# A change to a kernel

A Trainium2 kernel in Tile. Each change is traced through the code before it is run; then its result is given, and at the end why.

## The inputs

The reference program's inputs, by name, type and shape:

~~~text
L0_attn_a_x: float32 [4, 512, 128]
L0_attn_a_q_w: float32 [16, 64, 128]
L0_attn_a_q_b: float32 [16, 1, 64]
L0_attn_a_k_w: float32 [16, 64, 128]
L0_attn_a_k_b: float32 [16, 1, 64]
L0_attn_a_v_w: float32 [16, 64, 128]
L0_attn_a_v_b: float32 [16, 1, 64]
L0_attn_a_l_w: float32 [128, 1024]
L0_attn_a_l_b: float32 [1, 128]
L0_attn_b_w_attn: float32 [384, 128]
L0_attn_b_w_proj: float32 [128, 128]
L0_ffn_Wr: float32 [128, 16]
L0_ffn_Wg: float32 [16, 128, 64]
L0_ffn_Wu: float32 [16, 128, 64]
L0_ffn_Wd: float32 [16, 64, 128]
L0_ffn_Sg: float32 [128, 128]
L0_ffn_Su: float32 [128, 128]
L0_ffn_Sd: float32 [128, 128]
L1_attn_a_slope_rate: float32 [8, 1, 1]
L1_attn_a_qkvu_w: float32 [512, 128]
L1_attn_a_qkvu_b: float32 [512]
L1_attn_a_out_w: float32 [128, 128]
L1_attn_a_out_b: float32 [128]
L1_attn_a_theta: float32 [8, 1, 16]
L1_attn_b_w_norm_in: float32 [128]
L1_attn_b_w_norm_out: float32 [128]
L1_attn_b_router_w1: float32 [128, 64]
L1_attn_b_router_w2: float32 [64, 3]
L1_attn_b_router_b2: float32 [3]
L1_attn_b_ttt_w1: float32 [128, 32]
L1_attn_b_ttt_b1: float32 [32]
L1_attn_b_ttt_w2: float32 [32, 32]
L1_attn_b_ttt_b2: float32 [32]
L1_attn_b_lambdas: float32 [8]
L1_attn_b_slr_wq1: float32 [128, 32]
L1_attn_b_slr_wq2: float32 [128, 32]
L1_attn_b_slr_wk1: float32 [128, 32]
L1_attn_b_slr_wk2: float32 [128, 32]
L1_attn_b_slr_wv: float32 [128, 32]
L1_attn_b_slr_wo: float32 [32, 128]
L1_attn_b_slr_lam: float32 []
L1_attn_b_landmarks: float32 [64, 128]
L1_attn_b_mix_w: float32 [256, 128]
L1_attn_b_bus_compress: float32 [128, 128]
L1_attn_b_bus_expand: float32 [128, 128]
L1_attn_b_bus_publish: float32 [128, 128]
L1_ffn_W1: float32 [512, 128]
L1_ffn_b1: float32 [512]
L1_ffn_W2: float32 [128, 512]
L1_ffn_b2: float32 [128]
L2_attn_a_Wq: float32 [128, 128]
L2_attn_a_bq: float32 [128]
L2_attn_a_Wk: float32 [128, 128]
L2_attn_a_bk: float32 [128]
L2_attn_a_Wv: float32 [128, 128]
L2_attn_a_bv: float32 [128]
L2_attn_a_Wo: float32 [128, 128]
L2_attn_a_bo: float32 [128]
L2_attn_a_beta: float32 [1]
L2_attn_b_in_proj_w: float32 [512, 128]
L2_attn_b_conv_w: float32 [256, 4]
L2_attn_b_conv_b: float32 [256]
L2_attn_b_x_proj_w: float32 [96, 256]
L2_attn_b_dt_proj_w: float32 [256, 64]
L2_attn_b_dt_proj_b: float32 [256]
L2_attn_b_A_log: float32 [256, 16]
L2_attn_b_D: float32 [256]
L2_attn_b_out_proj_w: float32 [128, 256]
L2_ffn_gate_w: float32 [8, 128]
L2_ffn_gate_b: float32 [8]
L2_ffn_w1: float32 [8, 128, 176]
L2_ffn_b1: float32 [8, 176]
L2_ffn_w3: float32 [8, 128, 176]
L2_ffn_b3: float32 [8, 176]
L2_ffn_w2: float32 [8, 176, 128]
L2_ffn_b2: float32 [8, 128]
L2_ffn_sw1: float32 [128, 176]
L2_ffn_sb1: float32 [176]
L2_ffn_sw3: float32 [128, 176]
L2_ffn_sb3: float32 [176]
L2_ffn_sw2: float32 [176, 128]
L2_ffn_sb2: float32 [128]
L3_attn_a_qkv_w: float32 [128, 384]
L3_attn_a_qkv_b: float32 [384]
L3_attn_a_out_w: float32 [128, 128]
L3_attn_a_out_b: float32 [128]
L3_attn_b_in_proj_w: float32 [128, 512]
L3_attn_b_conv_w: float32 [256, 1, 4]
L3_attn_b_conv_b: float32 [256]
L3_attn_b_x_proj_w: float32 [256, 96]
L3_attn_b_dt_proj_w: float32 [64, 256]
L3_attn_b_dt_proj_b: float32 [256]
L3_attn_b_A_log: float32 [256, 16]
L3_attn_b_D_param: float32 [256]
L3_attn_b_out_proj_w: float32 [256, 128]
L3_ffn_wf: float32 [128, 128]
L3_ffn_uf: float32 [128, 128]
L3_ffn_bf: float32 [128]
L3_ffn_wi: float32 [128, 128]
L3_ffn_ui: float32 [128, 128]
L3_ffn_bi: float32 [128]
L3_ffn_wc: float32 [128, 128]
L3_ffn_uc: float32 [128, 128]
L3_ffn_bc: float32 [128]
L3_ffn_wo: float32 [128, 128]
L3_ffn_uo: float32 [128, 128]
L3_ffn_bo: float32 [128]
L3_ffn_in_c: float32 [128]
~~~

## The kernel

This version passes the check below. Parts that the changes do not touch are left out, as marked.

~~~python
from contextlib import ExitStack
import numpy as np
import concourse.bacc as bacc
import concourse.bass as bass
import concourse.tile as tile
from concourse import mybir
# ... lines 7 to 12 stand in the diff
PSUM = bass.MemoryType.PSUM
P = 128
B, S, D = 4, 512, 128
NT = B * S
NC = NT // P
CB = S // P
NEG = -1.0e30
FIRST = ("L0a", "L0f", "L0b")
SECOND = ("L1a", "L1f", "L1b")
LATE = ("L2a", "L2f", "L2b", "L3a", "L3f", "L3b")
class Pack:
    def __init__(self):
        self.groups = {}
        self.at = {}
# ... lines 27 to 34 left out
        self.at[name] = (group, off, a.shape)
    def row(self, name, a, part="rows"):
        a = np.asarray(a).reshape(-1)
        rows = self.rows[part]
        self.row_at[name] = (part, sum(x.size for x in rows), a.size)
        rows.append(a)
# ... lines 41 to 90 left out
    for n, at in (("q", 0), ("k", 128)):
# ... lines 92 to 98 left out
    for n, at in (("q", 0), ("k", 128)):
# ... lines 100 to 104 left out
    wide = np.arange(256)
    wide = np.where(wide % 32 < 16, wide // 32 * 16 + wide % 32, -1)
# ... lines 107 to 197 left out
class Plan:
    def __init__(self):
        self.todo = {}
    def at(self, n, f, *a):
        self.todo.setdefault(n, []).append((f, a))
    def run(self, n):
        for f, a in self.todo.pop(n, []):
            f(*a)
class Net:
    def __init__(self, ctx, tc, pk, dram):
        self.ctx, self.tc, self.nc, self.pk = ctx, tc, tc.nc, pk
        nc = self.nc
# ... lines 210 to 224 stand in the diff
        self.load(second, *SECOND)
        self.ident = cp.tile([P, P], F32, name="ident")
# ... lines 227 to 236 stand in the diff
            self.w[g] = pool.tile([P, a.shape[1]], F32, name="w_" + g)
            self.nc.sync.dma_start(self.w[g], a)
    def load_rows(self, pool, part):
        a = self.dram[part]
        self.rows[part] = pool.tile([P, a.shape[1]], F32, name=part)
        self.nc.sync.dma_start(self.rows[part], a.partition_broadcast(P))
    def load_late(self):
        if "L2a" not in self.w:
            late = self.ctx.enter_context(self.tc.tile_pool(name="late", bufs=1))
            self.load(late, *LATE)
            self.load_rows(late, "late")
    def W(self, name):
        g, off, (r, c) = self.pk.at[name]
        return self.w[g][:r, off : off + c]
    def row(self, name):
        part, off, n = self.pk.row_at[name]
        return self.rows[part][:, off : off + n]
    def mm(self, out, lhsT, rhs, start=True, stop=True, pin=False):
        i = self.nc.tensor.matmul(out, lhsT, rhs, start=start, stop=stop)
        if pin:
            self.tc.keep_in_program_order(i)
    def tr(self, out, in_, pin=True):
        i = self.nc.tensor.transpose(out, in_, self.ident)
# ... lines 260 to 297 stand in the diff
        iota = self.row("iota16")[:, :n].unsqueeze(1).to_broadcast(shape)
        cur = sp.tile(shape, F32, name="t2_cur")
        nc.vector.tensor_copy(cur, p)
        for _ in range(2):
            m = sp.tile([P, NC], F32, name="t2_m")
            c = sp.tile(shape, F32, name="t2_c")
            nc.vector.tensor_reduce(m, cur, AX.X, ALU.max)
            nc.vector.tensor_tensor(c, cur, m.unsqueeze(2).to_broadcast(shape), ALU.not_equal)
# ... lines 306 to 312 left out
    def softmax_tok(self, sp, logits, n):
        nc = self.nc
        shape = [P, NC, n]
# ... lines 316 to 322 left out
        nc.vector.reciprocal(z, z)
        nc.vector.tensor_tensor(e, e, z.unsqueeze(2).to_broadcast(shape), ALU.mult)
        return e
    def L0a(self):
        nc, tc = self.nc, self.tc
        LAG = 6
        with (
            tc.tile_pool(name="l0a_s", bufs=1) as sp,
# ... lines 331 to 337 stand in the diff
            v, q, k, z, es, vz, pc, ct = {}, {}, {}, {}, {}, {}, {}, {}
            def query(m):
                b, pr = divmod(m, 8)
                ps = pp.tile([P, S], F32, tag="mm", name="ps_q")
# ... lines 342 to 346 left out
                ps = pp.tile([P, S], F32, tag="mm", name="ps_k")
# ... lines 348 to 350 left out
            def value(b, c):
# ... lines 352 to 355 left out
                at = b * S + j * P
                ps = pp.tile([P, S], F32, tag="mm", name="ps_v")
                self.mm(ps, xT[:, at : at + P], vw[:, hs], pin=True)
                nc.vector.tensor_tensor(v[b][:, j, hs], ps, vb[:, hs], ALU.add)
            def scores(n):
# ... lines 361 to 370 left out
                for hh in range(2):
                    nc.scalar.activation(
# ... lines 373 to 375 left out
                        bias=mx[:, hh : hh + 1],
# ... lines 377 to 391 left out
                    pc[m] = pp.tile([P, S], F32, tag="ctx", name="ps_c")
# ... lines 393 to 407 left out
            def output(b, j):
                po = pp.tile([P, D], F32, tag="mm", name="ps_o")
                for pr in range(8):
                    self.mm(
                        po,
                        ct[8 * b + pr][:, j * P : j * P + P],
                        lw[:, pr * D : pr * D + D],
                        start=pr == 0,
                        stop=pr == 7,
                        pin=True,
# ... lines 418 to 424 stand in the diff
                value(0, c)
            for m in range(1, 8 * B):
# ... lines 427 to 432 stand in the diff
                if n < 32 * B:
                    scores(n)
# ... lines 435 to 444 stand in the diff
        )
        sel = sp.tile([P, n, wide], F32, name="sel")
        nc.vector.tensor_copy(sel, quarter[:, :n].unsqueeze(2).to_broadcast([P, n, wide]))
        sel = sel.rearrange("p e f -> p (e f)")
        cw = sp.tile([P, NC, 4, 32], F32, name="cw")
        nc.gpsimd.memset(cw, 0.0)
        nc.gpsimd.memset(cw[:, :, :, n : n + 1], 1.0)
        cwT = sp.tile([P, NT], F32, name="cwT")
        hc, po = {}, {}
        plan = Plan()
        def turn(b):
            tok = cw[:, CB * b : CB * b + CB].rearrange("p c r q -> p c (r q)")
            self.transposed(pp, "u", cwT[:, b * S : b * S + S], tok, pin=True)
        def weigh(b, k):
            m = min(4, weighed - 4 * k)
            ps = pp.tile([P, 4, S], F32, tag="c", name="ps_c", bufs=1)
            for r in range(m):
                at = (4 * k + r) * P
                rs = slice(32 * r, 32 * r + 32)
# ... lines 464 to 468 left out
        def output(b, k):
            if k == 0:
                po[b] = pp.tile([P, CB, D], F32, tag="mm", name="ps_o")
            for j in (2 * k, 2 * k + 1):
                for m in range(NH):
                    r = last if m == NH - 1 else P
                    self.mm(
                        po[b][:, j],
                        hc[b][:r, m, j * P : j * P + P],
                        w2[:r, m * D : m * D + D],
                        start=m == 0,
                        stop=bias is None and m == NH - 1,
                        pin=True,
                    )
                if bias is not None:
                    at = b * S + j * P
                    self.mm(po[b][:, j], cwT[: n + 1, at : at + P], bias, start=False, pin=True)
            if k == 1:
                self.add_to_x(b, po[b])
        for b in range(B):
            for k in range((weighed + 3) // 4):
                at = max(NH * b + min(4 * k + 4, weighed), LAG + 2 * k)
                plan.at(at, weigh, b, k)
# ... lines 492 to 503 stand in the diff
                    turn(b)
            plan.run(m)
    def L0f(self):
        nc, tc = self.nc, self.tc
        with (
            tc.tile_pool(name="l0f_s", bufs=1) as sp,
# ... lines 510 to 516 stand in the diff
                for c in range(NC):
                    self.mm(pl[:, c], xT[:, c * P : c * P + P], self.W("f0_wr"), pin=True)
                pr = self.softmax_tok(sp, pl, 16)
                t2 = self.top2(sp, pr, pr, 16)
                nc.vector.tensor_copy(
                    cw[:, :, :, 0:16], t2.unsqueeze(2).to_broadcast([P, NC, 4, 16])
                )
            def hidden(b, m, hc):
                xb, cs = xT[:, b * S : b * S + S], slice(m * P, m * P + P)
                pg = pp.tile([P, S], F32, tag="mm", name="ps_g")
                self.mm(pg, wg[:, cs], xb, pin=True)
                pu = pp.tile([P, S], F32, tag="u", name="ps_u")
                self.mm(pu, wu[:, cs], xb, pin=True)
# ... lines 530 to 536 stand in the diff
        NK, DROP = 448, S - 391
# ... lines 538 to 552 stand in the diff
            tri = sp.tile([P, P], F32, name="tri")
# ... lines 554 to 571 left out
            ):
                imp = pi.tile([P, S], F32, name="imp")
                steps = [(b, g, j) for b in range(B) for g in range(4) for j in (3, 2, 1, 0)]
                def weights(n):
# ... lines 576 to 579 left out
                    for t in range(2):
# ... lines 581 to 597 left out
                        for u in range(2):
                            nc.scalar.activation(
# ... lines 600 to 602 left out
                                bias=mx[:, u : u + 1],
# ... lines 604 to 620 left out
                last = None
                for n in range(64):
# ... lines 623 to 625 left out
                    last = now
# ... lines 627 to 631 left out
            vt = [sp.tile([P, CB, 16, 32], F32, name=f"v{n}") for n in range(2)]
# ... lines 633 to 654 left out
            with (
                tc.tile_pool(name="l0b_p2", bufs=3, space=PSUM) as pp,
                tc.tile_pool(name="l0b_p3", bufs=1, space=PSUM) as po_,
            ):
# ... lines 659 to 680 left out
                    pt = po_.tile([P, CB, P], F32, tag="mm", name="ps_t")
# ... lines 682 to 686 left out
                    pv = po_.tile([P, CB, 16, 8], F32, tag="mm", name="ps_v")
# ... lines 688 to 723 left out
                def divide(n, ot):
                    b, g, _ = split(n)
                    if g == 0:
                        o[b] = rp.tile([P, CB, 16, 8], F32, tag="o", name="o", bufs=2)
                    pt = po_.tile([P, CB, 4, 32], F32, tag="mm", name="ps_ot")
# ... lines 729 to 740 left out
                def turn(n, b):
                    oT = rp.tile([P, S], F32, tag="oT", name="oT", bufs=2)
                    self.transposed(
                        po_, "mm", oT, o[b].rearrange("p j h d -> p j (h d)"), pin=True
                    )
                    plan.at(n + LAG + 4, project, b, oT)
                def project(b, oT):
                    px = po_.tile([P, CB, D], F32, tag="mm", name="ps_x")
# ... lines 749 to 773 left out
        with self.tc.tile_pool(name="l1a_t", bufs=2) as tp:
# ... lines 775 to 792 left out
    def L1a(self):
        nc, tc = self.nc, self.tc
# ... lines 795 to 801 stand in the diff
            nc.gpsimd.affine_select(
# ... lines 803 to 823 left out
            nc.vector.tensor_tensor(sl, sl, head.unsqueeze(1).to_broadcast([P, 2, 4]), ALU.mult)
            past = sp.tile([P, 2], F32, name="past")
            nc.vector.tensor_reduce(past, sl, AX.X, ALU.add)
            rp = es.enter_context(tc.tile_pool(name="l1a_r", bufs=2))
            vt = [sp.tile([P, CB, 8, 32], F32, name=f"v{n}") for n in range(2)]
            wt = [sp.tile([P, 2, CB, 4, 32], F32, name=f"w{n}") for n in range(2)]
            for t in vt + wt:
                nc.gpsimd.memset(t, 0.0)
            vb = self.row("a1_vb").rearrange("p (h d) -> p h d", h=8)
# ... lines 833 to 838 stand in the diff
                        self.mm(ps, self.W(f"a1_{n}w")[:, g * P : g * P + P], xT[:, bs], pin=True)
                        t = rp.tile([P, S], F32, tag=n, name="qk", bufs=4)
                        nc.scalar.activation(t, ps, AF.Silu, bias=self.W(f"a1_{n}b")[:, g : g + 1])
                        nc.gpsimd.tensor_tensor(t, t, trig[g], ALU.mult)
                        qk[n, g, b] = t
                ps = pp.tile([P, CB, 8, 16], F32, tag="mm", name="ps_v")
# ... lines 845 to 855 left out
                    ps = pp.tile([P, S], F32, tag="mm", name="ps_u")
# ... lines 857 to 860 left out
            def others(b):
# ... lines 862 to 864 left out
                    ps = pp.tile([P, CB, P], F32, tag="mm", name="ps_tb")
# ... lines 866 to 868 left out
                ps = pp.tile([P, 2, CB, 4, 16], F32, tag="mm", name="ps_st")
# ... lines 870 to 874 left out
                st = rp.tile([P, 2, CB, 4, 16], F32, name="st")
# ... lines 876 to 942 left out
            def output(b):
                pm = pp.tile([P, CB], F32, tag="mm", name="ps_m")
                for j in range(CB):
                    for g in range(2):
                        self.mm(
                            pm[:, j : j + 1],
                            sq[b][:, g, j * P : j * P + P],
                            self.ones[:, 0:1],
                            start=g == 0,
                            stop=g == 1,
                            pin=True,
                        )
                px = pp.tile([P, CB, D], F32, tag="mm", name="ps_x")
                for j in range(CB):
                    for g in range(2):
                        self.mm(
                            px[:, j],
                            gt[b][:, g, j * P : j * P + P],
                            self.W("a1_ow")[:, g * P : g * P + P],
                            start=g == 0,
                            stop=g == 1,
# ... lines 964 to 977 stand in the diff
                    others(b)
                    within(b)
                if b > 0:
                    output(b - 1)
# ... lines 982 to 985 left out
    def ternary(self):
# ... lines 987 to 991 left out
        ):
            for n in ("w1", "w2"):
# ... lines 994 to 997 left out
                ps = pp.tile([P, 1], F32, name="ps" + n)
# ... lines 999 to 1002 left out
                nc.vector.scalar_tensor_tensor(w, w, h, t, ALU.is_gt, ALU.subtract)
                self.quant[n] = w
    def L1f(self):
# ... lines 1006 to 1008 left out
        w1, w2 = self.quant["w1"], self.quant["w2"]
        with (
            tc.tile_pool(name="l1f_s", bufs=1) as sp,
# ... lines 1012 to 1019 stand in the diff
                    self.mm(ps, w1[:, m * P : m * P + P], xT[:, b * S : b * S + S])
                    nc.scalar.activation(h[:, m], ps, AF.Relu, bias=self.W("f1_b1")[:, m : m + 1])
                po = pp.tile([P, CB, D], F32, tag="o", name="ps_o")
                for j in range(CB):
                    for m in range(4):
                        self.mm(
                            po[:, j],
                            h[:, m, j * P : j * P + P],
                            w2[:, m * D : m * D + D],
# ... lines 1029 to 1035 stand in the diff
        m = sp.tile([r, 1], F32, name=name + "_m")
        z = sp.tile([r, 1], F32, name=name + "_z")
        nc.vector.tensor_reduce(m, ps, AX.X, ALU.max, negate=True)
        nc.vector.tensor_scalar(m, m, scale, None, ALU.mult)
        nc.scalar.activation(out, ps, AF.Exp, bias=m, scale=scale, accum_out=z)
        nc.vector.reciprocal(z, z)
# ... lines 1042 to 1060 stand in the diff
                )
# ... lines 1062 to 1104 left out
            for b in range(B):
                bs = slice(b * S, b * S + S)
# ... lines 1107 to 1111 left out
                    ps = pp.tile([64, S], F32, tag="mm", name="ps_qk")
# ... lines 1113 to 1138 left out
                    ps = pp.tile([P, CB, P], F32, tag="mm", name="ps_aT")
# ... lines 1140 to 1147 left out
                ps = pp.tile([P, S], F32, tag="mm", name="ps_slr")
# ... lines 1149 to 1154 left out
                ps = pp.tile([P, CB, D], F32, tag="mm", name="ps_o")
# ... lines 1156 to 1162 left out
                ms = rp.tile([P, CB], F32, name="ms")
# ... lines 1164 to 1170 stand in the diff
                    )
                ob = out[:, CB * b : CB * b + CB]
                nc.gpsimd.tensor_tensor(ob, y, x0[:, CB * b : CB * b + CB], ALU.add)
                ps = pp.tile([P, 1], F32, tag="sm", name="ps_mean")
                for j in range(CB):
                    self.mm(ps, ob[:, j], self.ones[:, 0:1], start=j == 0, stop=j == CB - 1)
# ... lines 1177 to 1183 left out
            for b in range(B):
                ctx = rp.tile([P, P], F32, name="ctx")
                nc.vector.tensor_copy(ctx, cur[:, b : b + 1].to_broadcast([P, P]))
                ps = pp.tile([P, D], F32, tag="sm", name="ps_be")
                self.mm(ps, ctx, self.W("b1_be"))
                ob = out[:, CB * b : CB * b + CB]
                xb = self.x[:, CB * b : CB * b + CB]
                nc.gpsimd.tensor_tensor(xb, xb, ob, ALU.add)
# ... lines 1192 to 1197 stand in the diff
            tc.tile_pool(name="l2a_s", bufs=1) as sp,
# ... lines 1199 to 1211 stand in the diff
                    ps = pp.tile([P, S], F32, tag="mm", name="ps_1")
                    self.mm(ps, self.W(f"a2_{n}w"), xb)
                    t = rp.tile([P, S], F32, tag="t", name="t")
                    nc.scalar.activation(t, ps, AF.Identity, bias=self.W(f"a2_{n}b"))
                    ps = pp.tile([P, S], F32, tag="mm2", name="ps_2")
                    self.mm(ps, self.W(f"a2_{n}ow"), xb)
                    nc.vector.scalar_tensor_tensor(
                        t, ps, self.W(f"a2_{n}ob"), t, ALU.add, ALU.subtract
# ... lines 1220 to 1223 left out
                ps = pp.tile([P, S], F32, tag="mm", name="ps_v")
# ... lines 1225 to 1244 left out
                nc.vector.reciprocal(den, den)
                nc.vector.tensor_tensor(num, num, den, ALU.mult)
# ... lines 1247 to 1253 stand in the diff
        with (
            tc.tile_pool(name="l2f_s", bufs=1) as sp,
# ... lines 1256 to 1262 stand in the diff
                pl = pp.tile([P, NC, 8], F32, tag="u", name="ps_l")
                for c in range(NC):
                    self.mm(pl[:, c], xT[:, c * P : c * P + P], self.W("f2_gw"), pin=True)
                pr = self.softmax_tok(sp, pl, 8)
                bi = sp.tile([P, NC, 8], F32, name="bi")
                gb = self.row("f2_gb").unsqueeze(1).to_broadcast([P, NC, 8])
                nc.vector.tensor_tensor(bi, pr, gb, ALU.add)
                t2 = self.top2(sp, bi, pr, 8)
                nc.vector.tensor_copy(cw[:, :, :, 0:8], t2.unsqueeze(2).to_broadcast([P, NC, 4, 8]))
            def hidden(b, m, hc):
                n = P if m < NH - 1 else 48
                xb, cs = xT[:, b * S : b * S + S], slice(m * P, m * P + n)
                p1 = pp.tile([P, S], F32, tag="mm", name="ps_1")
                self.mm(p1[:n], w1[:, cs], xb, pin=True)
                p3 = pp.tile([P, S], F32, tag="u", name="ps_3")
                self.mm(p3[:n], w3[:, cs], xb, pin=True)
                t = rp.tile([P, S], F32, name="t")
                nc.scalar.activation(t[:n], p1[:n], AF.Identity, bias=b1[:n, m : m + 1])
                nc.vector.scalar_tensor_tensor(
                    t[:n], p3[:n], b3[:n, m : m + 1], t[:n], ALU.add, ALU.mult
# ... lines 1283 to 1297 stand in the diff
            am = sp.tile([P, 32], F32, name="am")
# ... lines 1299 to 1301 left out
            nc.gpsimd.tensor_tensor(
                wc,
                w["in"][:, :256].unsqueeze(1).to_broadcast([P, 4, 256]),
                self.row(g + "_cw").rearrange("p (i c) -> p i c", i=4),
# ... lines 1306 to 1326 left out
            u, sz, dl, du, br, cr = {}, {}, {}, {}, {}, {}
            def bank(name):
# ... lines 1329 to 1334 stand in the diff
                    for i in (3, 2, 1, 0):
                        self.mm(
                            ps[:, 3 - i :],
                            wc[:, i, c * P : c * P + P],
                            xT[:, xb : xb + S - 3 + i],
# ... lines 1340 to 1349 left out
                for c in range(2):
                    ps = bank("ps_z")
                    self.mm(
                        ps,
                        w["in"][:, 256 + c * P : 256 + c * P + P],
                        xT[:, xb : xb + S],
# ... lines 1356 to 1358 left out
                    if c == 0:
                        yield
                u[b] = rp.tile([P, 2, S], F32, name="u")
# ... lines 1362 to 1367 stand in the diff
                cr[b] = rp.tile([P, S], F32, name="cr")
                def project(out, at, n):
                    ps = bank("ps_d")
                    for c in range(2):
                        self.mm(
                            ps[:n],
                            w["xp"][:, c * 320 + at : c * 320 + at + n],
# ... lines 1375 to 1382 left out
                dl[b] = rp.tile([P, 2, S], F32, name="dl")
                du[b] = rp.tile([P, 2, S], F32, name="du")
                e, w1, ln = (rp.tile([P, 2, S], F32, name=n, bufs=1) for n in ("e", "w1", "ln"))
                for c in range(2):
# ... lines 1387 to 1389 left out
                    nc.vector.tensor_scalar(dl[b][:, c], ps, db, 0.0, ALU.add, ALU.max)
                    nc.scalar.activation(e[:, c], ps, AF.Abs, bias=db)
# ... lines 1392 to 1404 stand in the diff
                project(cr[b], 192, P)
                yield
            plan = Plan()
# ... lines 1408 to 1418 left out
            def decay(n):
                b, c, i, h = place(n)
                da[n] = pp.tile([P, 2, S], F32, tag="dl", name="ps_dl", bufs=2)
                spread_over(da[n], dl, n)
                for t in range(2):
                    at = 16 * c + 4 * (2 * t + h) + i
                    nc.scalar.activation(
                        da[n][:, t], da[n][:, t], AF.Exp, scale=am[:, at : at + 1]
                    )
            def scan(n):
# ... lines 1429 to 1436 stand in the diff
                )
                for t in range(2):
                    nc.vector.tensor_tensor_scan(
# ... lines 1440 to 1446 stand in the diff
                b, c, i, _ = place(n)
# ... lines 1448 to 1462 left out
                if n % 8 == 6:
# ... lines 1464 to 1472 stand in the diff
                    for c in range(2):
                        self.mm(
                            ps[:, j],
                            y[b][:, c, j * P : j * P + P],
                            w["ow"][:, c * D : c * D + D],
                            start=c == 0,
                            stop=c == 1,
                            pin=True,
                        )
                self.add_to_x(b, ps)
            for _ in prepare(0):
                pass
            decay(0)
            for n in range(16 * B + 14):
                if n < 16 * B:
# ... lines 1488 to 1491 left out
                    if b + 1 < B:
# ... lines 1493 to 1502 stand in the diff
        nc, tc = self.nc, self.tc
# ... lines 1504 to 1510 stand in the diff
                out=tri,
# ... lines 1512 to 1518 left out
            tri8 = tri.unsqueeze(1).to_broadcast([P, 8, P])
# ... lines 1520 to 1534 left out
            vb = self.row("a3_vb").unsqueeze(1).to_broadcast([P, CB, D])
            bias = self.W("a3_b")
            one = self.ones[:, 0:1].to_broadcast([P, S])
# ... lines 1538 to 1543 stand in the diff
                    t = rp.tile([P, S], F32, tag=f"f{n}", name="f")
                    ex = rp.tile([P, S], F32, name="ex")
                    bn = bias[:, n : n + 1]
                    nc.scalar.activation(ex, ps, AF.Exp, bias=bn)
# ... lines 1548 to 1550 left out
                ps = pp.tile([P, CB, D], F32, tag="mm", name="ps_v")
# ... lines 1552 to 1565 left out
                ps = pp.tile([P, CB - 1, P], F32, tag="mm", name="ps_tb")
# ... lines 1567 to 1573 left out
                ps = pp.tile([P, CB - 1, P], F32, tag="mm", name="ps_st")
# ... lines 1575 to 1588 left out
            def within(b):
                for i in range(4):
                    sc = [pp.tile([P, 2, CB, P], F32, tag="sc", name="ps_s") for _ in range(2)]
                    for j in range(CB):
                        js = slice(j * P, j * P + P)
                        for r_ in range(4):
                            rs = slice(32 * r_, 32 * r_ + 32)
# ... lines 1596 to 1607 left out
            def sums(b):
                pn = pp.tile([P, S], F32, tag="n", name="ps_n", bufs=1)
                self.mm(pn, same, kc[b], pin=True)
                po = pp.tile([P, S], F32, tag="o", name="ps_o", bufs=1)
# ... lines 1612 to 1627 left out
                nc.vector.reciprocal(r[b], r[b])
                nc.vector.tensor_tensor(r[b], r[b], po, ALU.mult)
            def output(b):
# ... lines 1631 to 1637 stand in the diff
                    past(b)
                    within(b)
                if b > 0:
                    output(b - 1)
# ... lines 1642 to 1647 left out
    def L3f(self):
        nc, tc = self.nc, self.tc
        with (
            tc.tile_pool(name="l3f_s", bufs=1) as sp,
# ... lines 1652 to 1661 stand in the diff
                    ps = pp.tile([P, S], F32, tag="g" + n, name="ps_g")
                    self.mm(ps, self.W("f3_w" + n), xb, stop=False)
                    self.mm(ps, self.W("f3_u" + n), c, start=False)
                    gates[n] = rp.tile([P, S], F32, tag="g" + n, name="gate")
                    nc.scalar.activation(gates[n], ps, fn, bias=self.W("f3_b" + n))
                nc.vector.tensor_tensor(gates["f"], gates["f"], c, ALU.mult)
                nc.gpsimd.tensor_tensor(gates["i"], gates["i"], gates["c"], ALU.mult)
                nc.vector.tensor_tensor(c, gates["f"], gates["i"], ALU.add)
            bo = self.row("f3_bo").unsqueeze(1).to_broadcast([P, CB, D])
            for b in range(B):
                po = pp.tile([P, CB, D], F32, tag="mm", name="ps_o")
                for j in range(CB):
                    at = b * S + j * P
                    self.mm(po[:, j], xT[:, at : at + P], self.W("f3_wo"), stop=False)
                    self.mm(po[:, j], c[:, j * P : j * P + P], self.W("f3_uo"), start=False)
                h = rp.tile([P, CB, D], F32, name="h")
                nc.vector.tensor_tensor(h, po, bo, ALU.add)
# ... lines 1679 to 1684 stand in the diff
    "L2a", "L2f", "L2b", "L2f",
    "L3a", "L3f", "L3b", "L3f",
)
def kernel(**inputs):
# ... lines 1689 to 1691 left out
    dram = {
        n: nc.dram_tensor(n, a.shape, mybir.dt.from_np(a.dtype), kind="ExternalInput").ap()
        for n, a in arrays.items()
    }
# ... lines 1696 to 1702 stand in the diff
            if not s.startswith(("L0", "L1")):
                net.second.close()
            getattr(net, s)()
        o = out.rearrange("b (j p) d -> p (b j) d", p=P)
        net.first.close()
        net.second.close()
        for b in range(B):
            nc.sync.dma_start(o[:, CB * b : CB * b + CB], net.x[:, CB * b : CB * b + CB])
    r = run_bass_kernel_spmd(nc, [arrays], core_ids=[0])
    return r.results[0]["out"]
~~~

## The check

Each version is built for the chip and then run in the instruction-level simulator with its race detector on. The run must end, and the outputs must be finite and agree with the reference within bounds. A version can fail by a data race, a semaphore race, a deadlock, NaN or inf, wrong values, a read of memory that it has not written, or a refusal by the build. The simulator fills memory that was never written with NaN and refuses most reads of bytes that still belong to an earlier tile. Tile gives a tile its slot at its first write; tiles of one tag take their slots in the order in which the code first writes them, while other ready work may be reordered; a deadlock over slots is found when the kernel is built. The race detector takes semaphore waits and drains, with what follows from them, as order. Queue order serves between TensorE's matmuls and transposes, except in the row-tile case below; on another engine it does not order a compute instruction's write after an earlier compute instruction's read, whatever the distance. It also counts as data races, when nothing orders them, two engines on one PSUM bank and 32-partition quadrant, reads included; two matmuls from different row tiles of one tiling mode into one bank and quadrant; and two Pool instructions in which different Q7 cores both read or both write the same 16 partitions, the cores being counted from each operand's start partition. A wait on an engine's compute instruction covers its earlier compute instructions. Most reads of SBUF or PSUM bytes last written under another tensor's name are refused, padding included.

## Change 1, to the kernel above

~~~diff
--- before.py
+++ after.py
@@ -7,6 +7,7 @@
 from concourse.bass_utils import run_bass_kernel_spmd
 from concourse.masks import make_identity
 F32 = mybir.dt.float32
+I32 = mybir.dt.int32
 AF = mybir.ActivationFunctionType
 ALU = mybir.AluOpType
 AX = mybir.AxisListType
@@ -210,15 +211,18 @@
         cp = ctx.enter_context(tc.tile_pool(name="const", bufs=1))
         self.cp = cp
         self.x = cp.tile([P, NC, D], F32, name="x")
+        self.xn = cp.tile([P, NC, D], F32, name="xn")
+        self.ln = ctx.enter_context(tc.tile_pool(name="ln", bufs=2))
         x_in = dram["x"].rearrange("b (j p) d -> p (b j) d", p=P)
         for b in range(B):
             nc.sync.dma_start(self.x[:, CB * b : CB * b + CB], x_in[:, CB * b : CB * b + CB])
         self.w, self.dram = {}, dram
-        self.second, self.first = ExitStack(), ExitStack()
+        self.second, self.first, self.zeroth = ExitStack(), ExitStack(), ExitStack()
         second = self.second.enter_context(tc.tile_pool(name="second", bufs=1, side="right"))
         first = self.first.enter_context(tc.tile_pool(name="first", bufs=1, side="right"))
+        zeroth = self.zeroth.enter_context(tc.tile_pool(name="zeroth", bufs=1, side="right"))
         self.load(cp, "const")
-        self.load(first, *FIRST[:1])
+        self.load(zeroth, *FIRST[:1])
         self.rows = {}
         self.load_rows(cp, "rows")
         self.load(first, *FIRST[1:])
@@ -227,10 +231,9 @@
         make_identity(nc, self.ident)
         self.ones = cp.tile([P, P], F32, name="ones")
         nc.gpsimd.memset(self.ones, 1.0)
-        self.eps = {}
-        for n, v in (("1e-5", 1e-5), ("1e-6", 1e-6), ("f32", 1.1920929e-07)):
-            self.eps[n] = cp.tile([P, 1], F32, name="eps" + n.replace("-", "_"))
-            nc.gpsimd.memset(self.eps[n], v)
+        self.final = False
+        for b in range(B):
+            self.norm(b)
     def load(self, pool, *groups):
         for g in groups:
             a = self.dram["w_" + g]
@@ -260,38 +263,57 @@
         if pin:
             self.tc.keep_in_program_order(i)
     def rsqrt(self, out, in_, eps, scale=1.0):
-        self.nc.scalar.activation(out, in_, AF.Sqrt, bias=self.eps[eps], scale=scale)
-        self.nc.vector.reciprocal(out, out)
+        nc = self.nc
+        v, t = (self.ln.tile(list(out.shape), F32, tag=f"{n}{out.shape[1]}", name=n) for n in "vt")
+        nc.vector.tensor_scalar(v, in_, scale, eps, ALU.mult, ALU.add)
+        bits = out.bitcast(I32)
+        nc.vector.tensor_scalar(bits, v.bitcast(I32), 1, None, ALU.arith_shift_right)
+        nc.vector.tensor_scalar(bits, bits, -1.0, float(0x5F3759DF), ALU.mult, ALU.add)
+        for _ in range(4):
+            nc.vector.scalar_tensor_tensor(t, out, -0.5, out, ALU.mult, ALU.mult)
+            nc.vector.tensor_tensor(t, t, v, ALU.mult)
+            nc.vector.scalar_tensor_tensor(out, t, 1.5, out, ALU.add, ALU.mult)
     def transposed(self, pp, tag, outT, tok, pin=False):
         ps = pp.tile([P, CB, P], F32, tag=tag, name="ps_tr")
         for j in range(CB):
             self.tr(ps[:, j], tok[:, j], pin)
         self.nc.scalar.copy(outT, ps.rearrange("p j t -> p (j t)"))
-    def norm(self, sp, pp, keep=False):
+    def norm(self, b):
         nc = self.nc
-        xT = sp.tile([P, NT], F32, name="xT")
-        with self.tc.tile_pool(name="ln", bufs=1) as lp:
-            st = lp.tile([P, NC, 6], F32, name="ln_st")
-            mv = lp.tile([P, NC, 2], F32, name="ln_mv")
-            rs = lp.tile([P, NC], F32, name="ln_rs")
-            xn = (sp if keep else lp).tile([P, NC, D], F32, name="xn")
-            for c in range(NC):
-                nc.vector.bn_stats(st[:, c], self.x[:, c])
-                nc.vector.bn_aggr(mv[:, c], st[:, c])
-            self.rsqrt(rs, mv[:, :, 1], "1e-5")
-            for c in range(NC):
-                nc.vector.tensor_scalar(
-                    xn[:, c], self.x[:, c], mv[:, c, 0:1], rs[:, c : c + 1], ALU.subtract, ALU.mult
-                )
-            for b in range(B):
-                self.transposed(pp, "mm", xT[:, b * S : b * S + S], xn[:, CB * b : CB * b + CB])
-        return (xn, xT) if keep else xT
-    def add_to_x(self, b, ps, bias=None):
+        st = self.ln.tile([P, CB, 6], F32, name="ln_st")
+        mv = self.ln.tile([P, CB, 2], F32, name="ln_mv")
+        rs = self.ln.tile([P, CB], F32, name="ln_rs")
+        for j in range(CB):
+            nc.vector.bn_stats(st[:, j], self.x[:, CB * b + j])
+        for j in range(CB):
+            nc.vector.bn_aggr(mv[:, j], st[:, j])
+        self.rsqrt(rs, mv[:, :, 1], 1e-5)
+        for j in range(CB):
+            nc.vector.tensor_scalar(
+                self.xn[:, CB * b + j],
+                self.x[:, CB * b + j],
+                mv[:, j, 0:1],
+                rs[:, j : j + 1],
+                ALU.subtract,
+                ALU.mult,
+            )
+    def turn(self, pp, xT, b, tag="mm"):
+        self.transposed(
+            pp, tag, xT[:, b * S : b * S + S], self.xn[:, CB * b : CB * b + CB], pin=True
+        )
+    def add_bias(self, row):
+        for b in range(B):
+            xb = self.x[:, CB * b : CB * b + CB]
+            self.nc.gpsimd.tensor_tensor(
+                xb, xb, self.row(row).unsqueeze(1).to_broadcast([P, CB, D]), ALU.add
+            )
+    def add_to_x(self, b, ps):
         xb = self.x[:, CB * b : CB * b + CB]
         self.nc.vector.tensor_tensor(xb, xb, ps, ALU.add)
-        if bias is not None:
-            bb = self.row(bias).unsqueeze(1).to_broadcast([P, CB, D])
-            self.nc.gpsimd.tensor_tensor(xb, xb, bb, ALU.add)
+        self.done(b)
+    def done(self, b):
+        if not self.final:
+            self.norm(b)
     def top2(self, sp, p, probs, n):
         nc = self.nc
         shape = [P, NC, n]
@@ -331,7 +353,8 @@
             tc.tile_pool(name="l0a_r", bufs=3) as rp,
             tc.tile_pool(name="l0a_p", bufs=2, space=PSUM) as pp,
         ):
-            xT = self.norm(sp, pp)
+            xT = sp.tile([P, NT], F32, name="xT")
+            self.add_bias("a0_lb")
             qw, kw, vw, lw = (self.W("a0_" + n) for n in ("qw", "kw", "vw", "lw"))
             qb, kb, vb = self.W("a0_qb"), self.W("a0_kb"), self.row("a0_vb")
             plan = Plan()
@@ -418,7 +441,9 @@
                     )
                 xj = self.x[:, CB * b + j]
                 nc.vector.tensor_tensor(xj, xj, po, ALU.add)
-                nc.gpsimd.tensor_tensor(xj, xj, self.row("a0_lb"), ALU.add)
+                if j == CB - 1:
+                    self.done(b)
+            self.turn(pp, xT, 0)
             query(0)
             key(0)
             for c in range(8):
@@ -427,6 +452,7 @@
                 plan.at(4 * m - 4, query, m)
                 plan.at(4 * m - 3, key, m)
             for b in range(1, B):
+                plan.at(32 * (b - 1) + 1, self.turn, pp, xT, b)
                 for c in range(8):
                     plan.at(32 * (b - 1) + 4 * c + 2, value, b, c)
             for n in range(32 * B + LAG + 16):
@@ -435,10 +461,10 @@
                 if 0 <= n - LAG < 32 * B:
                     sums(n - LAG)
                 plan.run(n)
-    def experts(self, pools, NH, last, weighed, n, wide, gates, hidden, w2, bias=None):
+    def experts(self, pools, xT, NH, last, weighed, n, wide, gates, hidden, w2, bias=None):
         nc = self.nc
         sp, rp, pp = pools
-        LAG = 9
+        LAG = 12
         quarter = sp.tile([P, 32], F32, name="quarter")
         nc.vector.tensor_reduce(
             quarter, self.ident.rearrange("p (r q) -> p q r", r=4), AX.X, ALU.add
@@ -492,12 +518,15 @@
             at = max(at, NH * b + NH - 1) + 2
             plan.at(at, output, b, 0)
             plan.at(at + 1, output, b, 1)
-        gates(cw)
         for m in range(NH * B + 4):
             if m < NH * B:
                 b, k = divmod(m, NH)
                 if k == 0:
                     hc[b] = rp.tile([P, NH, S], F32, name="hc", bufs=2)
+                if m < B:
+                    self.turn(pp, xT, m)
+                if m == B:
+                    gates(cw)
                 hidden(b, k, hc[b])
             if m == LAG - 1:
                 for b in range(B):
@@ -510,7 +539,7 @@
             tc.tile_pool(name="l0f_r", bufs=3) as rp,
             tc.tile_pool(name="l0f_p", bufs=2, space=PSUM) as pp,
         ):
-            xT = self.norm(sp, pp)
+            xT = sp.tile([P, NT], F32, name="xT")
             wg, wu, wd = self.W("f0_Wg"), self.W("f0_Wu"), self.W("f0_Wd")
             def gates(cw):
                 pl = pp.tile([P, NC, 16], F32, tag="u", name="ps_l")
@@ -530,7 +559,7 @@
                 sg = rp.tile([P, S], F32, name="sg")
                 nc.scalar.activation(sg, pg, AF.Silu)
                 nc.vector.tensor_tensor(hc[:, m], sg, pu, ALU.mult)
-            self.experts((sp, rp, pp), 9, P, 8, 16, 64, gates, hidden, wd)
+            self.experts((sp, rp, pp), xT, 9, P, 8, 16, 64, gates, hidden, wd)
     def L0b(self):
         nc, tc = self.nc, self.tc
         SC = 8.0**-0.5
@@ -538,15 +567,18 @@
         with ExitStack() as es:
             sp = es.enter_context(tc.tile_pool(name="l0b_s", bufs=1))
             with tc.tile_pool(name="l0b_p0", bufs=2, space=PSUM) as pp:
-                xT = self.norm(sp, pp)
+                xT = sp.tile([P, NT], F32, name="xT")
                 q = [sp.tile([P, NT], F32, name=f"q{g}") for g in range(4)]
                 k = [sp.tile([P, NT], F32, name=f"k{g}") for g in range(4)]
                 for b in range(B):
                     bs = slice(b * S, b * S + S)
+                    self.turn(pp, xT, b)
                     for g in range(4):
                         for t, n, s in ((q, "q", SC), (k, "k", 1.0)):
                             ps = pp.tile([P, S], F32, tag="mm", name="ps_qk")
-                            self.mm(ps, self.W(f"b0_{n}w")[:, g * P : g * P + P], xT[:, bs])
+                            self.mm(
+                                ps, self.W(f"b0_{n}w")[:, g * P : g * P + P], xT[:, bs], pin=True
+                            )
                             nc.scalar.activation(
                                 t[g][:, bs], ps, AF.Identity, bias=self.W("aug_" + n), scale=s
                             )
@@ -795,7 +827,8 @@
         with ExitStack() as es:
             sp = es.enter_context(tc.tile_pool(name="l1a_s", bufs=1))
             pp = es.enter_context(tc.tile_pool(name="l1a_p", bufs=2, space=PSUM))
-            xT = self.norm(sp, pp)
+            xT = sp.tile([P, NT], F32, name="xT")
+            self.add_bias("a1_ob")
             trig = self.rotations(sp)
             tri = sp.tile([P, P], F32, name="tri1")
             nc.gpsimd.memset(tri, 1.0)
@@ -833,6 +866,7 @@
             qk, u, em, po, gt, sq = {}, {}, {}, {}, {}, {}
             def project(b):
                 bs = slice(b * S, b * S + S)
+                self.turn(pp, xT, b)
                 for n in ("k", "q"):
                     for g in range(2):
                         ps = pp.tile([P, S], F32, tag="mm", name="ps_qk")
@@ -964,14 +998,13 @@
                             pin=True,
                         )
                 rs = rp.tile([P, CB], F32, name="rs")
-                self.rsqrt(rs, pm, "1e-6", scale=1.0 / D)
+                self.rsqrt(rs, pm, 1e-6, scale=1.0 / D)
                 xb = self.x[:, CB * b : CB * b + CB]
                 for j in range(CB):
                     nc.vector.scalar_tensor_tensor(
                         xb[:, j], px[:, j], rs[:, j : j + 1], xb[:, j], ALU.mult, ALU.add
                     )
-                ob = self.row("a1_ob").unsqueeze(1).to_broadcast([P, CB, D])
-                nc.gpsimd.tensor_tensor(xb, xb, ob, ALU.add)
+                self.done(b)
             project(0)
             for b in range(B + 1):
                 if b < B:
@@ -1012,8 +1045,10 @@
             tc.tile_pool(name="l1f_r", bufs=2) as rp,
             tc.tile_pool(name="l1f_p", bufs=2, space=PSUM) as pp,
         ):
-            xT = self.norm(sp, pp)
+            xT = sp.tile([P, NT], F32, name="xT")
+            self.add_bias("f1_b2")
             for b in range(B):
+                self.turn(pp, xT, b)
                 h = rp.tile([P, 4, S], F32, name="h")
                 for m in range(4):
                     ps = pp.tile([P, S], F32, tag="mm", name="ps_h")
@@ -1029,7 +1064,7 @@
                             start=m == 0,
                             stop=m == 3,
                         )
-                self.add_to_x(b, po, "f1_b2")
+                self.add_to_x(b, po)
     def row_softmax(self, sp, out, ps, n, scale, name):
         nc = self.nc
         r = ps.shape[0]
@@ -1042,19 +1077,20 @@
         nc.vector.tensor_scalar(out, out, z, None, ALU.mult)
     def L1b(self):
         nc, tc = self.nc, self.tc
-        SC = 32.0**-0.5
+        SC, EPS = 32.0**-0.5, 1.1920929e-07
         with (
             tc.tile_pool(name="l1b_s", bufs=1) as sp,
             tc.tile_pool(name="l1b_r", bufs=2) as rp,
             tc.tile_pool(name="l1b_p", bufs=2, space=PSUM) as pp,
         ):
-            x0, xT = self.norm(sp, pp, keep=True)
+            xT = sp.tile([P, NT], F32, name="xT")
+            x0 = self.xn
             sq = sp.tile([P, NC, D], F32, name="sq")
             rs = sp.tile([P, NC], F32, name="rs")
             xr = sp.tile([P, NC, D], F32, name="xr")
             nc.gpsimd.tensor_tensor(sq, x0, x0, ALU.mult)
             nc.vector.tensor_reduce(rs, sq, AX.X, ALU.add)
-            self.rsqrt(rs, rs, "f32", scale=1.0 / D)
+            self.rsqrt(rs, rs, EPS, scale=1.0 / D)
             for c in range(NC):
                 nc.vector.scalar_tensor_tensor(
                     xr[:, c], x0[:, c], rs[:, c : c + 1], self.row("b1_wni"), ALU.mult, ALU.mult
@@ -1164,7 +1200,7 @@
                 nc.vector.tensor_copy(y, ps)
                 nc.gpsimd.tensor_tensor(y2, y, y, ALU.mult)
                 nc.vector.tensor_reduce(ms, y2, AX.X, ALU.add)
-                self.rsqrt(ms, ms, "f32", scale=1.0 / D)
+                self.rsqrt(ms, ms, EPS, scale=1.0 / D)
                 for j in range(CB):
                     nc.vector.scalar_tensor_tensor(
                         y[:, j], y[:, j], ms[:, j : j + 1], self.row("b1_wno"), ALU.mult, ALU.mult
@@ -1192,6 +1228,7 @@
                 nc.vector.scalar_tensor_tensor(
                     xb, ps.unsqueeze(1).to_broadcast([P, CB, D]), 0.1, xb, ALU.mult, ALU.add
                 )
+                self.done(b)
     def L2a(self):
         nc, tc = self.nc, self.tc
         with (
@@ -1199,13 +1236,15 @@
             tc.tile_pool(name="l2a_r", bufs=2) as rp,
             tc.tile_pool(name="l2a_p", bufs=2, space=PSUM) as pp,
         ):
-            xT = self.norm(sp, pp)
+            xT = sp.tile([P, NT], F32, name="xT")
+            self.add_bias("a2_ob")
             be = sp.tile([P, 1], F32, name="be")
             nbe = sp.tile([P, 1], F32, name="nbe")
             nc.scalar.activation(be, self.row("a2_beta"), AF.Exp)
             nc.vector.tensor_scalar(nbe, be, -1.0, None, ALU.mult)
             one = self.ones[:, 0:1].to_broadcast([P, S])
             for b in range(B):
+                self.turn(pp, xT, b)
                 xb = xT[:, b * S : b * S + S]
                 pq = {}
                 for n in ("q", "k"):
@@ -1247,7 +1286,7 @@
                 po = pp.tile([P, CB, D], F32, tag="o", name="ps_o")
                 for j in range(CB):
                     self.mm(po[:, j], num[:, j * P : j * P + P], self.W("a2_ow"))
-                self.add_to_x(b, po, "a2_ob")
+                self.add_to_x(b, po)
     def L2f(self):
         nc, tc = self.nc, self.tc
         NH = 13
@@ -1256,7 +1295,7 @@
             tc.tile_pool(name="l2f_r", bufs=3) as rp,
             tc.tile_pool(name="l2f_p", bufs=2, space=PSUM) as pp,
         ):
-            xT = self.norm(sp, pp)
+            xT = sp.tile([P, NT], F32, name="xT")
             w1, w3, w2 = self.W("f2_w1"), self.W("f2_w3"), self.W("f2_w2")
             b1, b3 = self.W("f2_b1"), self.W("f2_b3")
             def gates(cw):
@@ -1283,15 +1322,14 @@
                 )
                 nc.scalar.activation(hc[:n, m], t[:n], AF.Silu)
             self.experts(
-                (sp, rp, pp), NH, 48, 11, 8, 176, gates, hidden, w2, self.W("f2_b2")
+                (sp, rp, pp), xT, NH, 48, 11, 8, 176, gates, hidden, w2, self.W("f2_b2")
             )
     def mamba(self, g):
         nc, tc = self.nc, self.tc
         LAG = 4
         with ExitStack() as es:
             sp = es.enter_context(tc.tile_pool(name=g + "_s", bufs=1))
-            with tc.tile_pool(name=g + "_n", bufs=2, space=PSUM) as pp:
-                xT = self.norm(sp, pp)
+            xT = sp.tile([P, NT], F32, name="xT")
             rp = es.enter_context(tc.tile_pool(name=g + "_r", bufs=2))
             pp = es.enter_context(tc.tile_pool(name=g + "_p", bufs=1, space=PSUM))
             w = {n: self.W(f"{g}_{n}") for n in ("in", "cb", "xp", "dw", "db", "al", "d", "ow")}
@@ -1329,6 +1367,9 @@
                 return pp.tile([P, S], F32, tag="mm", name=name)
             def prepare(b):
                 xb = b * S
+                self.turn(pp, xT, b)
+                yield
+                eng = nc.vector if b == 0 else nc.gpsimd
                 raw = rp.tile([P, 2, 2, S], F32, name="raw", bufs=1)
                 for c in range(2):
                     ps = bank("ps_x")
@@ -1362,6 +1403,7 @@
                 sz[b] = rp.tile([P, 2, S], F32, name="sz")
                 nc.scalar.activation(u[b], raw[:, 0], AF.Silu)
                 nc.scalar.activation(sz[b], raw[:, 1], AF.Silu)
+                yield
                 yield
                 xd = rp.tile([64, S], F32, name="xd", bufs=1)
                 br[b] = rp.tile([P, S], F32, name="br")
@@ -1392,13 +1434,13 @@
                     if c == 0:
                         yield
                 nc.scalar.activation(e, e, AF.Exp, scale=-1.0)
-                nc.gpsimd.tensor_scalar(w1, e, 1.0, None, ALU.add)
+                eng.tensor_scalar(w1, e, 1.0, None, ALU.add)
                 nc.scalar.activation(ln, w1, AF.Ln)
-                nc.gpsimd.tensor_scalar(w1, w1, 1.0, None, ALU.subtract)
-                nc.gpsimd.tensor_tensor(w1, w1, e, ALU.subtract)
-                nc.gpsimd.tensor_tensor(ln, ln, w1, ALU.subtract)
-                nc.gpsimd.tensor_tensor(dl[b], dl[b], ln, ALU.add)
-                nc.gpsimd.tensor_tensor(du[b], dl[b], u[b], ALU.mult)
+                eng.tensor_scalar(w1, w1, 1.0, None, ALU.subtract)
+                eng.tensor_tensor(w1, w1, e, ALU.subtract)
+                eng.tensor_tensor(ln, ln, w1, ALU.subtract)
+                eng.tensor_tensor(dl[b], dl[b], ln, ALU.add)
+                eng.tensor_tensor(du[b], dl[b], u[b], ALU.mult)
                 yield
                 project(br[b], 64, P)
                 yield
@@ -1429,8 +1471,6 @@
                 b = n // 16
                 ps = pp.tile([P, 2, S], F32, tag="du", name="ps_du")
                 spread_over(ps, du, n)
-                if n + 1 < 16 * B:
-                    decay(n + 1)
                 ht = rp.tile([P, 2, S], F32, name="ht", bufs=3)
                 nc.vector.tensor_tensor(
                     ht, ps, br[b].unsqueeze(1).to_broadcast([P, 2, S]), ALU.mult
@@ -1440,7 +1480,7 @@
                         ht[:, t], da[n][:, t], ht[:, t], 0.0, ALU.mult, ALU.add
                     )
                 hc[n] = rp.tile([P, 2, S], F32, name="hc", bufs=6)
-                nc.gpsimd.tensor_tensor(
+                (nc.vector if n == 16 * B - 1 else nc.gpsimd).tensor_tensor(
                     hc[n], ht, cr[b].unsqueeze(1).to_broadcast([P, 2, S]), ALU.mult
                 )
             def read(n):
@@ -1464,9 +1504,11 @@
                     nc.vector.scalar_tensor_tensor(
                         y[b][:, c], u[b][:, c], w["d"][:, c : c + 1], yp[c], ALU.mult, ALU.add
                     )
-                    nc.gpsimd.tensor_tensor(y[b][:, c], y[b][:, c], sz[b][:, c], ALU.mult)
+                    (nc.vector if n == 16 * B - 2 else nc.gpsimd).tensor_tensor(
+                        y[b][:, c], y[b][:, c], sz[b][:, c], ALU.mult
+                    )
                     if c == 1:
-                        plan.at(16 * b + 16 + 13, output, b)
+                        plan.at(16 * b + 16 + 13 if b + 1 < B else n + LAG + 2, output, b)
             def output(b):
                 ps = bank("ps_o").rearrange("p (j d) -> p j d", j=CB)
                 for j in range(CB):
@@ -1493,10 +1535,9 @@
                         next(ahead, None)
                 if n % 2 == 1 and 0 <= n - 1 - LAG < 16 * B:
                     read(n - 1 - LAG)
-                if n == 16 * B + LAG + 2:
-                    output(B - 1)
-                elif n < 16 * B:
-                    plan.run(n)
+                if n + 1 < 16 * B:
+                    decay(n + 1)
+                plan.run(n)
     def L2b(self):
         self.mamba("L2b")
     def L3a(self):
@@ -1504,7 +1545,8 @@
         with ExitStack() as es:
             sp = es.enter_context(tc.tile_pool(name="l3a_s", bufs=1))
             pp = es.enter_context(tc.tile_pool(name="l3a_p", bufs=2, space=PSUM))
-            xT = self.norm(sp, pp)
+            xT = sp.tile([P, NT], F32, name="xT")
+            self.add_bias("a3_ob")
             tri = sp.tile([P, P], F32, name="tri3")
             nc.gpsimd.memset(tri, 1.0)
             nc.gpsimd.affine_select(
@@ -1538,6 +1580,7 @@
             q, k, v, km, em, wt, kc, r = {}, {}, {}, {}, {}, {}, {}, {}
             def project(b):
                 bs = slice(b * S, b * S + S)
+                self.turn(pp, xT, b)
                 for n, to in ((1, k), (0, q)):
                     ps = pp.tile([P, S], F32, tag="mm", name="ps_f")
                     self.mm(ps, self.W("a3_w")[:, n * P : n * P + P], xT[:, bs], pin=True)
@@ -1631,7 +1674,7 @@
                 ps = pp.tile([P, CB, D], F32, tag="mm", name="ps_o")
                 for j in range(CB):
                     self.mm(ps[:, j], r[b][:, j * P : j * P + P], self.W("a3_ow"), pin=True)
-                self.add_to_x(b, ps, "a3_ob")
+                self.add_to_x(b, ps)
             project(0)
             for b in range(B + 1):
                 if b < B:
@@ -1652,10 +1695,11 @@
             tc.tile_pool(name="l3f_r", bufs=2) as rp,
             tc.tile_pool(name="l3f_p", bufs=2, space=PSUM) as pp,
         ):
-            xT = self.norm(sp, pp)
+            xT = sp.tile([P, NT], F32, name="xT")
             c = sp.tile([P, S], F32, name="c")
             nc.vector.tensor_copy(c, self.W("f3_in_c").to_broadcast([P, S]))
             for b in range(B):
+                self.turn(pp, xT, b)
                 xb = xT[:, b * S : b * S + S]
                 gates = {}
                 for n, fn in (("f", AF.Sigmoid), ("i", AF.Sigmoid), ("c", AF.Tanh)):
@@ -1679,6 +1723,7 @@
                 nc.scalar.activation(h, h, AF.Tanh)
                 xb = self.x[:, CB * b : CB * b + CB]
                 nc.vector.tensor_tensor(xb, xb, h, ALU.add)
+                self.done(b)
 STAGES = (
     "L0a", "L0f", "L0b", "L0f",
     "L1a", "L1f", "L1b", "L1f",
@@ -1696,7 +1741,10 @@
     out = nc.dram_tensor("out", (B, S, D), F32, kind="ExternalOutput").ap()
     with tile.TileContext(nc) as tc, ExitStack() as ctx:
         net = Net(ctx, tc, pk, dram)
-        for s in STAGES:
+        for n, s in enumerate(STAGES):
+            net.final = n == len(STAGES) - 1
+            if n > 0:
+                net.zeroth.close()
             if not s.startswith("L0"):
                 net.first.close()
                 net.load_late()
~~~

### Trace

1. The diff, hunk by hunk.
- `I32` is added.
- `__init__`: persistent `xn` [128,16,128] fp32 (8 KiB per partition) in `const`, new pool `ln` (bufs=2), L0a weights in a new right-side pool `zeroth`.
- The `eps` tiles go; `norm(b)` runs four times at start.
- `rsqrt` becomes a VectorE bit trick with four Newton steps (`ln` tags v4, t4, v16, t16). `norm` works per batch. New `turn`, `add_bias`, `done`.
- L0a, L1a, L1f, L2a, L3a: output bias added to `x` at stage start; `turn` per batch into `xT`, PSUM tag "mm".
- `experts`: LAG 9 to 12; `turn` at m<4, `gates` at m==4.
- L0b: `turn` per batch, pinned matmuls.
- L1b: `xT` allocated, `x0 = self.xn`, EPS immediate, `done(b)` at the end.
- mamba: `turn` plus two yields in `prepare`, engine switches, `decay` moved, last `output` through the plan.
- L3f: `turn`, `done`.
- Main loop: `net.final`, `zeroth.close()`.

2. Is `rsqrt` legal and accurate? The shift has int32 in and out on SBUF, VectorE. The Trainium skill, "DVE: scalar operands, raw-bit mode, write accounting and state across instructions", describes shifts on the 32-bit lane and says the ALU is fp32, inexact past 2^24. For v=1: bits 0x3F800000, shifted 0x1FC00000, and 0x5F3759DF minus that is 0x3F7759DF, about 0.966. Rounding near 1.6e9 costs up to 64 to 128 units of the mantissa, about 1e-5 relative. Newton: t = -0.5·y·y, t·v, y = (t+1.5)·y, which is the correct step; 3.4% error falls to fp32 level by the third step. Whether the builder takes the integer `1` for the shift is not decided by printed lines.

3. Aliased calls `rsqrt(rs, rs, ...)` and `rsqrt(ms, ms, ...)`: `v` is computed from `in_` before `bits` overwrites `out`, and later steps read only `v`, `t`, `out`. In L1a `in_` is PSUM `pm`, a single tensor input with SBUF output; legal on VectorE.

4. Is moving the bias early sound? At stage start `xn` already holds norm of `x`, written by `done(b)` of the previous stage or by `__init__`. `add_bias` writes `x` after those norm reads; Tile tracks that write-after-read. The stage then reads `xn`, adds its output to `x`, and normalises. The sum x+bias+out is unchanged. The `a2_ob` and `a3_ob` rows are in the part `rows`, which `load_rows(cp, "rows")` in `__init__` loads before any stage call.

5. Right-side pools open second, first, zeroth and close zeroth (n=1), first (L1a), second (L2a): stack order. L0a runs only at n=0, so no later read of its weights. A repeated `close()` on an empty ExitStack does nothing. The SBUF total cannot be formed from printed lines; the old per-stage `xn` of 8 KiB is now permanent.

6. L0a. `turn(pp, xT, 0)` precedes `query(0)`. For b=1 turn runs at step 1; `value(1,0)` at 2; `query(8)` at 28. For b=3 turn at 65, `value(3,0)` at 66, `query(24)` at 92. Each column block of `xT` is written before use. `done(b)` rewrites only `xn` batch b, after output (b,3), long after turn(b).

7. `experts`, L0f (NH=9, loop m=0..39). m=0: turn(0), then `hidden(0,0)` reads columns 0:512. Turns 1..3 at m=1..3, `gates` at m=4 reads all 2048 columns, all written. `cwT` is written at m=11. weigh(0,0) at max(4,12)=12, weigh(0,1) at max(8,14)=14, output(0) at 16 and 17. `hc` has two slots; hc[2] is first written at m=18, after output(0). Last batch: weigh at 31, 35, output at 37, 38, inside 0..39.

L2f (NH=13, m=0..55): batch 0 weigh at 12, 14, 16, output 18, 19; hc[2] at 26. Batch 3: weigh 43, 47, 50, output max(50,51)+2=53, 54, inside. `pl` in tag "u" is allocated after pu(3), before pu(4); its readers are VectorE/ScalarE softmax work, needing no later matmul, so no slot cycle appears.

8. mamba. In this PSUM pool "mm" has one slot; `ps_tr` is [128,4,128] fp32, one bank, same size as `bank()`, freed by the ScalarE copy. No bank added. `decay(n+1)` still follows scan(n)'s matmuls, two `dl` slots. Last batch: `read(62)` runs at n=67, has n%8==6 and c=1, plans output at 62+4+2=68; `plan.run(68)` lies within range(78). Batch 2 output at 61, batch 0 at 29. `prepare` has two more yields; the lines that create `ahead` and some of the yields are left out, so whether it still finishes is undecided.

9. L1a, L1f, L2a, L3a, L3f, L0b: each has `self.turn(pp, xT, b)` before the first `xT[:, bs]` read of that batch. L3f calls `done(b)` only in its second loop, after all four turns. With `final` set, the last L3f skips the norm, and `x` is stored.

10. L1b: who writes `xT`? The passing line was `x0, xT = self.norm(sp, pp, keep=True)`, whose last loop transposed `xn` into `xT`. The new lines are `xT = sp.tile([P, NT], F32, name="xT")` and `x0 = self.xn`. The three hunks in L1b are the header, the `rsqrt(ms, ...)` call and the final `done(b)`; none contains `self.turn`. So nothing added writes this tile.

11. Is it read? Most of the body lines 1062 to 1163 are left out. The printed lines show `bs = slice(b * S, b * S + S)` followed by `ps_qk` projections of shape [64,S], which could read `xT[:, bs]` or a transposed form of `xr`. The old `norm` returned `xT` unconditionally, so the name may have been dead, or overwritten with a transpose of `xr`: the printed lines compute `xr`, an RMS-normalised, weighted copy in token layout, whose projections need a transpose of `xr`, not of `x0`. The printed residual `ob = y + x0` uses only the token layout. A read of unwritten `xT` is therefore possible but not shown; the deciding lines are hidden.

12. `x0` aliasing in L1b: `x0` batch b is read in the first batch loop (`tensor_tensor(ob, y, x0[...])`); `done(b)` overwrites `xn` only in the last loop, after all of those. The last loop reads `out` and `self.x`, not `x0`.

13. Weighing. No printed line shows a certain fault. The possible ones, in order met: a build refusal for SBUF or for the int32 shift; an incomplete `prepare`; and L1b's `xT`, the only stage that allocates the tile with its former writer removed and no `turn` added. Its removed writer is certain from the diff, and the old code requested and unpacked that transpose. A read before any write would be refused. That is the strongest lead, so the forecast is a read of unwritten memory.

Verdict before the run: it reads memory that it has not written, or goes out of bounds (chance of passing: 42 in 100).

### Result

The version passed the check.

## Why change 1 passed

A near version read memory that it had not written, or went out of bounds:

~~~text
RuntimeError: Attempt to read data for sbuf tensor xT_236 (id: 38) accessed memory that's uninitialized
~~~

From that version to this one:

~~~diff
--- before.py
+++ after.py
@@ -450,9 +450,8 @@
                 value(0, c)
             for m in range(1, 8 * B):
-                if m % 8 == 6 and m < 8 * B - 2:
-                    plan.at(4 * m - 25, self.turn, pp, xT, m // 8 + 1)
                 plan.at(4 * m - 4, query, m)
                 plan.at(4 * m - 3, key, m)
             for b in range(1, B):
+                plan.at(32 * (b - 1) + 1, self.turn, pp, xT, b)
                 for c in range(8):
                     plan.at(32 * (b - 1) + 4 * c + 2, value, b, c)
~~~

The fragile place is the schedule of `turn` in L0a. `xT` is now a bare `sp.tile`, and only `self.turn(pp, xT, b)` fills columns `b*S : b*S+S`. The deciding rule comes from the code: a planned call happens only if `plan.run(n)` reaches its key, and the loop runs n from 0 to 149.

The line that keeps it right is `plan.at(32 * (b - 1) + 1, self.turn, pp, xT, b)`. Its keys are 1, 33 and 65, one step ahead of `value(b, 0)` at 2, 34 and 66, and ahead of `query` at 28, 60 and 92.

The near version used `plan.at(4 * m - 25, self.turn, pp, xT, m // 8 + 1)` for m = 6, 14 and 22. Its keys are -1, 31 and 63. Key -1 is never popped, so columns 512 to 1023 of `xT` are never written. The message names `xT_236` as uninitialized but does not name the reader. It is likely the matmul of `value(1, 0)` at step 2, which reads `xT[:, at : at + P]` of batch 1.

The fault the trace suspected, L1b's `xT` without a `turn`, is not in this version, since the run refused no read. Behaviour on a chip: not run.

The trace in hindsight. Step 13 went wrong: "the old code requested and unpacked that transpose." `keep=True` asked only for `xn`. The old `return (xn, xT) if keep else xT` handed back `xT` whether the caller needed it or not, as step 11 had noted. Step 11 also left the read "possible but not shown", yet step 13 ranked it as the forecast. No printed L1b line reads `xT`, and `xr` is built from `x0` in token layout, which points to L1b making its own transpose.

Step 10's conclusion holds, since no added line writes L1b's `xT`, but it does not show that the tile has no writer. `transposed` is older than `turn` and can write `xT`. Which left-out line writes it, if any, is not printed.

Step 6 did visit the real risk, and its keys 1, 2, 28, 65, 66 and 92 recount correctly. So do the counts of steps 7 and 8. With every printed place closed, a pass was the supported forecast.

To carry over. When the writer of a tile moves into a step-keyed plan, compute each key for the first, middle and last batch, and check that it lies inside the range the loop runs and before the first reader's key. A removed writer proves a read of unwritten memory only when a printed line reads the tile before any other write.
